# A change to a kernel

A Trainium2 kernel in Tile for eight cores. Each change is traced through the code before it is run; then its result is given, and at the end why.

## The inputs

From the reference program:

~~~python
kernel_name = 'mk_flamingo_gated_d1_seqx_r4_4e4fe0'
~~~

The reference program's inputs, by name, type and shape, before any split over the cores:

~~~text
x: bfloat16 [2, 1024, 256]
ctx_768: bfloat16 [2, 64, 192]
g_xattn: bfloat16 [1]
g_ffn: bfloat16 [1]
L0_xattn_g_x: bfloat16 [256]
L0_xattn_b_x: bfloat16 [256]
L0_xattn_g_c: bfloat16 [192]
L0_xattn_b_c: bfloat16 [192]
L0_xattn_Wq: bfloat16 [256, 1024]
L0_xattn_Wk: bfloat16 [192, 1024]
L0_xattn_Wv: bfloat16 [192, 1024]
L0_xattn_Wo: bfloat16 [1024, 256]
L0_ffn_router_w: bfloat16 [256, 8]
L0_ffn_router_b: bfloat16 [8]
L0_ffn_w1: bfloat16 [8, 256, 512]
L0_ffn_b1: bfloat16 [8, 512]
L0_ffn_w2: bfloat16 [8, 512, 256]
L0_ffn_b2: bfloat16 [8, 256]
L0_ffn_sw1: bfloat16 [2, 256, 512]
L0_ffn_sb1: bfloat16 [2, 512]
L0_ffn_sw2: bfloat16 [2, 512, 256]
L0_ffn_sb2: bfloat16 [2, 256]
~~~

## The kernel

This version passes the check below.

~~~python
import contextlib
import concourse.tile as tile
import concourse.bass as bass
from concourse import mybir
from concourse.libnrt import PhysicalAddress, get_dma_mask_from_physical, logical_to_physical_core_id
BF = mybir.dt.bfloat16
F32 = mybir.dt.float32
A = mybir.AluOpType
AF = mybir.ActivationFunctionType
AX = mybir.AxisListType
EPS = 1e-5
def input_shard_spec():
    return {
        "x": ("core_a", ("core_b", "hbm"), None),
        "ctx_768": ("core_a", None, None),
    }
def kernel(tc, ins, outs):
    nc = tc.nc
    out = outs[0]
    x_d, ctx_d = ins["x"], ins["ctx_768"]
    I = lambda n: ins["L0_xattn_" + n]
    Fi = lambda n: ins["L0_ffn_" + n]
    mm = nc.tensor.matmul
    V, S, G, T = nc.vector, nc.scalar, nc.gpsimd, nc.tensor
    SY = nc.sync
    with tc.sbuf_pool(name="sb", bufs=1) as sb:
        x_sb = sb.tile([128, 2, 256], BF, name="x_sb")
        SY.dma_start(out=x_sb[:], in_=x_d[0].rearrange("(p t) d -> p t d", t=2))
        c_sb = sb.tile([64, 192], BF, name="c_sb")
        S.dma_start(out=c_sb[:], in_=ctx_d[0])
        vx = sb.tile([128, 2, 2], F32, name="vx")
        vc = sb.tile([96, 2, 2], F32, name="vc")
        vcb = sb.tile([96, 2, 2], BF, name="vcb")
        for i in range(2):
            G.dma_start(out=vx[:, i, :], in_=I(("g_x", "b_x")[i])[:].rearrange("(p j) -> p j", j=2))
        wq = sb.tile([128, 2, 1024], BF, name="wq")
        SY.dma_start(out=wq[:], in_=I("Wq").rearrange("(p j) m -> p j m", j=2))
        for i in range(2):
            SY.dma_start(out=vcb[:, i, :], in_=I(("g_c", "b_c")[i])[:].rearrange("(p j) -> p j", j=2))
        wk = sb.tile([96, 2, 1024], BF, name="wk")
        SY.dma_start(out=wk[:], in_=I("Wk").rearrange("(p j) m -> p j m", j=2))
        tgr = sb.tile([128, 2], BF, name="tgr")
        SY.dma_start(out=tgr[:, 0:1], in_=ins["g_xattn"][:].unsqueeze(0).broadcast_to([128, 1]))
        SY.dma_start(out=tgr[:, 1:2], in_=ins["g_ffn"][:].unsqueeze(0).broadcast_to([128, 1]))
        wv = sb.tile([96, 2, 1024], BF, name="wv")
        SY.dma_start(out=wv[:], in_=I("Wv").rearrange("(p j) m -> p j m", j=2))
        wo = sb.tile([128, 8, 256], BF, name="wo")
        for hf in range(2):
            SY.dma_start(out=wo[64 * hf:64 * hf + 64],
                         in_=I("Wo")[512 * hf:512 * hf + 512].rearrange("(q p) d -> p q d", p=64))
        warm = sb.tile([128, 512], BF, name="warm")
        V.memset(warm[:], 0.0)
        epst = sb.tile([128, 2], F32, name="epst")
        V.memset(epst[:, 0:1], EPS * EPS)
        V.memset(epst[:, 1:2], EPS)
        idb = sb.tile([128, 128], BF, name="idb")
        V.memset(idb[:], 1.0)
        G.affine_select(out=idb[:], in_=idb[:], pattern=[[-1, 128]], compare_op=A.is_equal,
                        fill=0.0, base=0, channel_multiplier=1)
        mhalf = sb.tile([128, 2], F32, name="mhalf")
        G.memset(mhalf[:], -0.5)
        iota = sb.tile([128, 8], F32, name="iota")
        G.iota(iota[:], pattern=[[1, 8]], base=0, channel_multiplier=0, allow_small_or_imprecise_dtypes=True)
        blk = sb.tile([128, 128], BF, name="blk")
        V.memset(blk[:], 0.0)
        V.memset(blk[0:64, 0:64], 1.0)
        V.memset(blk[64:128, 64:128], 1.0)
        vB = sb.tile([128, 8, 128], BF, name="vB")
        V.memset(vB[:], 0.0)
        cT = sb.tile([10, 256], BF, name="cT")
        G.memset(cT[:], 1.0)
        every = sb.tile([128, 2, 7, 256], BF, name="every")
        V.memset(every[:, 0], 0.0)
        negm = sb.tile([128, 2, 2, 64], BF, name="negm")
        V.memset(negm[:], 0.0)
        sel0 = sb.tile([128, 8], BF, name="sel0")
        sel = sb.tile([128, 4, 2, 64], BF, name="sel")
        G.tensor_tensor(out=sel0[:], in0=idb[:, 0:8], in1=idb[:, 64:72], op=A.add)
        G.tensor_copy(out=sel[:], in_=sel0[:].rearrange("p (a b) -> p b a", a=2).unsqueeze(3).broadcast_to([128, 4, 2, 64]))
        G.memset(every[:, 1], 0.0)
        S.preload_act_table_set("natural_log_exp_and_others")
        rbb = sb.tile([128, 8], BF, name="rbb")
        SY.dma_start(out=rbb[:], in_=Fi("router_b")[:].unsqueeze(0).broadcast_to([128, 8]))
        rw = sb.tile([128, 2, 8], BF, name="rw")
        SY.dma_start(out=rw[:], in_=Fi("router_w").rearrange("(p j) e -> p j e", j=2))
        b1r = sb.tile([10, 512], BF, name="b1r")
        SY.dma_start(out=b1r[0:2, :], in_=Fi("sb1")[:])
        SY.dma_start(out=b1r[2:10, :], in_=Fi("b1")[:])
        w1s = sb.tile([128, 2, 2, 512], BF, name="w1s")
        SY.dma_start(out=w1s[:], in_=Fi("sw1").rearrange("e (p j) h -> p e j h", j=2))
        b2r = sb.tile([10, 256], BF, name="b2r")
        SY.dma_start(out=b2r[0:8, :], in_=Fi("b2")[:])
        SY.dma_start(out=b2r[8:10, :], in_=Fi("sb2")[:])
        w2s = sb.tile([128, 2, 4, 256], BF, name="w2s")
        SY.dma_start(out=w2s[:], in_=Fi("sw2").rearrange("e (k p) d -> p e k d", p=128))
        w1t, w2t = [], []
        for g in range(4):
            a = sb.tile([128, 2, 2, 512], BF, name=f"w1_{g}")
            b = sb.tile([128, 2, 4, 256], BF, name=f"w2_{g}")
            SY.dma_start(out=a[:], in_=Fi("w1")[2 * g:2 * g + 2].rearrange("e (p j) h -> p e j h", j=2))
            SY.dma_start(out=b[:], in_=Fi("w2")[2 * g:2 * g + 2].rearrange("e (k p) d -> p e k d", p=128))
            w1t.append(a)
            w2t.append(b)
        W1 = lambda e: w1s[:, e] if e < 2 else w1t[(e - 2) // 2][:, e % 2]
        W2 = lambda e: w2s[:, e] if e < 2 else w2t[(e - 2) // 2][:, e % 2]
        def stats(src, dst, nm):
            np_ = src.shape[0]
            st = sb.tile([np_, 6], F32, name=nm + "st")
            V.bn_stats(out=st[:], in_=src)
            V.bn_aggr(out=dst, in_=st[:])
        E = mybir.EngineType
        with tc.psum_pool(name="psA", bufs=1) as ps, contextlib.ExitStack() as order:
            def bank(nm, shape=(128, 512), dt=F32, tag="b", bufs=4):
                return ps.tile(list(shape), dt, name=nm, tag=tag, bufs=bufs)
            def small(nm, shape, dt):
                return ps.tile(list(shape), dt, name=nm, tag="tr", bufs=3)
            idle = [bank("idle", tag="f", bufs=1)]
            def fill(n, cols=128):
                for _ in range(n):
                    mm(idle[-1][:, 0:cols], lhsT=warm[:, 0:128], rhs=warm[:, 0:cols], start=True, stop=True)
            def rstd(mv, scale, eps):
                ln = sb.tile(list(mv.shape), F32, name="ln")
                S.activation(out=ln[:], in_=mv, func=AF.Ln, scale=scale, bias=eps)
                S.activation(out=mv, in_=ln[:], func=AF.Exp, scale=-0.5)
            order.enter_context(tc.manual_schedule(engines={E.PE, E.DVE, E.Activation}))
            fill(8, 512)
            mvx = sb.tile([128, 2, 2], F32, name="mvx")
            mvc = sb.tile([64, 2], F32, name="mvc")
            xn = sb.tile([128, 2, 256], BF, name="xn")
            xnT = sb.tile([128, 2, 256], BF, name="xnT")
            cn = sb.tile([64, 192], BF, name="cn")
            cnT = sb.tile([96, 2, 64], BF, name="cnT")
            stx = sb.tile([128, 2, 6], F32, name="stx")
            def norm_x(t):
                V.tensor_scalar(out=xn[:, t, :], in0=x_sb[:, t, :], scalar1=mvx[:, t, 0:1], scalar2=mvx[:, t, 1:2],
                                op0=A.subtract, op1=A.mult)
            def turn_x(t):
                px = [small("px", [128, 128], BF) for j in range(2)]
                for j in range(2):
                    T.transpose(out=px[j][:], in_=xn[:, t, j::2], identity=idb[:])
                V.tensor_scalar(out=xnT[:, 0, t * 128:(t + 1) * 128], in0=px[0][:],
                                scalar1=vx[:, 0, 0:1], scalar2=vx[:, 1, 0:1], op0=A.mult, op1=A.add)
                S.activation(out=xnT[:, 1, t * 128:(t + 1) * 128], in_=px[1][:], func=AF.Identity,
                             bias=vx[:, 1, 1:2], scale=vx[:, 0, 1:2])
            G.tensor_copy(out=vc[:], in_=vcb[:])
            V.bn_stats(out=stx[:, 0, :], in_=x_sb[:, 0, :])
            V.bn_aggr(out=mvx[:, 0, :], in_=stx[:, 0, :])
            rstd(mvx[:, 0, 1:2], 1.0 + EPS, epst[:, 0:1])
            stats(c_sb[:], mvc[:], "c")
            rstd(mvc[:, 1:2], 1.0, epst[0:64, 1:2])
            V.bn_stats(out=stx[:, 1, :], in_=x_sb[:, 1, :])
            norm_x(0)
            V.bn_aggr(out=mvx[:, 1, :], in_=stx[:, 1, :])
            V.tensor_scalar(out=cn[:], in0=c_sb[:], scalar1=mvc[:, 0:1], scalar2=mvc[:, 1:2],
                            op0=A.subtract, op1=A.mult)
            turn_x(0)
            rstd(mvx[:, 1, 1:2], 1.0 + EPS, epst[:, 0:1])
            qT = sb.tile([128, 8, 256], BF, name="qT")
            kT = sb.tile([128, 8, 64], BF, name="kT")
            def queries(t, half, evac):
                pq = bank("pq", (128, 4, 128))
                for i in range(4):
                    m = half * 4 + i
                    for j in range(2):
                        mm(pq[:, i, :], lhsT=wq[:, j, m * 128:(m + 1) * 128], rhs=xnT[:, j, t * 128:(t + 1) * 128],
                           start=(j == 0), stop=(j == 1))
                for i in range(0, 4, 4 // len(evac)):
                    n = 4 // len(evac)
                    m = half * 4 + i
                    evac[i // n](out=qT[:, m:m + n, t * 128:(t + 1) * 128], in_=pq[:, i:i + n, :])
            def keys():
                pk = bank("pk", (128, 8, 64))
                for m in range(8):
                    for j in range(2):
                        mm(pk[:, m, :], lhsT=wk[:, j, m * 128:(m + 1) * 128], rhs=cnT[:, j, :],
                           start=(j == 0), stop=(j == 1))
                S.copy(out=kT[:], in_=pk[:])
            def values(hh, evac):
                pv = small("pv", [128, 512], F32)
                r = slice(64 * hh, 64 * hh + 64)
                for j in range(2):
                    mm(pv[r, :], lhsT=cnT[:, j, :], rhs=wv[:, j, hh * 512:(hh + 1) * 512], start=(j == 0),
                       stop=(j == 1), tile_position=(0, 64 * hh))
                return lambda: evac(out=vB[r, :, r], in_=pv[r, :].rearrange("p (a b) -> p a b", b=64))
            pc = small("pc", [96, 2, 64], BF)
            for j in range(2):
                T.transpose(out=pc[:, j, :], in_=cn[:, j::2], identity=idb[0:64, 0:64])
            for j in range(2):
                V.tensor_scalar(out=cnT[:, j, :], in0=pc[:, j, :], scalar1=vc[:, 0, j:j + 1],
                                scalar2=vc[:, 1, j:j + 1], op0=A.mult, op1=A.add)
            queries(0, 0, [S.copy])
            norm_x(1)
            queries(0, 1, [V.tensor_copy])
            keys()
            turn_x(1)
            nmT = sb.tile([128, 2, 128], BF, name="nmT")
            aT = sb.tile([128, 2, 2, 4, 128], BF, name="aT")
            oT = sb.tile([128, 2, 4, 256], BF, name="oT")
            oS = sb.tile([128, 2, 2, 4, 2, 64], BF, name="oS")
            psm, pT, pd, po, recs = {}, {}, {}, {}, {}
            def scores(t, parities):
                for s in parities:
                    psm[t, s] = bank("psm", (128, 8, 64))
                for p in range(8):
                    for s in parities:
                        r = slice(64 * s, 64 * s + 64)
                        mm(psm[t, s][:, p, :], lhsT=qT[r, p, t * 128:(t + 1) * 128], rhs=kT[r, p, :],
                           start=True, stop=True, tile_position=(64 * s, 0))
            def row_max(t, s):
                V.tensor_reduce(out=negm[:, t, s, 0:8], in_=psm[t, s][:], axis=AX.X, op=A.max, negate=True)
            def turn_max(t, s, evac):
                pn = small("pn", [64, 128], BF)
                T.transpose(out=pn[:], in_=negm[:, t, s], identity=idb[:])
                evac(out=nmT[64 * s:64 * s + 64, t, :], in_=pn[:])
            def scores_T(t, s):
                pT[t, s] = bank("pT", (128, 4, 128))
                r = slice(64 * s, 64 * s + 64)
                for m in range(4):
                    for hf in range(2):
                        mm(pT[t, s][64 * hf:64 * hf + 64, m, :], lhsT=kT[r, hf * 4 + m, :],
                           rhs=qT[r, hf * 4 + m, t * 128:(t + 1) * 128], start=(m == 0), stop=False,
                           tile_position=(64 * s, 64 * hf), skip_group_check=True)
            def probs(t, s):
                for m in range(4):
                    mm(pT[t, s][:, m, :], lhsT=sel[64 * s:64 * s + 64, m].rearrange("p a b -> p (a b)"),
                       rhs=nmT[64 * s:64 * s + 64, t, :], start=False, stop=(m == 3), tile_position=(64 * s, 0),
                       skip_group_check=True)
            def exps(t, s):
                S.activation(out=aT[:, t, s], in_=pT[t, s][:], func=AF.Exp, scale=0.125)
            def weigh(t, s):
                pd[t, s] = small("pd", [128, 4, 2], F32)
                recs[t, s] = sb.tile([128, 4, 2], F32, name=f"rec{t}{s}")
                for m in range(4):
                    mm(pd[t, s][:, m, :], lhsT=aT[:, t, s, m, :], rhs=blk[:, ::64], start=True, stop=True)
                po[t, s] = small("po", [128, 4, 2, 64], F32)
                for m in range(4):
                    mm(po[t, s][:, m], lhsT=aT[:, t, s, m, :], rhs=vB[:, 2 * m + s, :], start=True, stop=True)
            def invert(t, s):
                V.reciprocal(out=recs[t, s][:], in_=pd[t, s][:])
            def normalize(t, s):
                V.tensor_tensor(out=oS[:, t, s], in0=po[t, s][:],
                                in1=recs[t, s][:].unsqueeze(3).broadcast_to([128, 4, 2, 64]), op=A.mult)
            def turn_rows(t, s, evac):
                pt = small("pt", [128, 4, 128], BF)
                for m in range(4):
                    T.transpose(out=pt[:, m, :], in_=oS[:, t, s, m].rearrange("p a b -> p (a b)"), identity=idb[:])
                evac(out=oT[:, s, :, t * 128:(t + 1) * 128], in_=pt[:])
            x2 = sb.tile([128, 2, 256], F32, name="x2")
            xfT = sb.tile([128, 2, 256], BF, name="xfT")
            mvf = sb.tile([128, 2, 2], F32, name="mvf")
            pw = {}
            def project(t, s):
                if s == 0:
                    pw[t] = bank("pw", (128, 256), tag="f", bufs=1) if t == 0 else small("pw", [128, 256], F32)
                for m in range(4):
                    mm(pw[t][:], lhsT=oT[:, s, m, t * 128:(t + 1) * 128], rhs=wo[:, 2 * m + s, :],
                       start=(s == 0 and m == 0), stop=(s == 1 and m == 3))
            def residual(t):
                V.scalar_tensor_tensor(out=x2[:, t, :], in0=pw[t][:], scalar=tg[:, 0:1], in1=x_sb[:, t, :],
                                       op0=A.mult, op1=A.add)
            def moments(t):
                stats(x2[:, t, :], mvf[:, t, :], f"f{t}")
                V.tensor_scalar(out=mvf[:, t, 1:2], in0=mvf[:, t, 1:2], scalar1=EPS, scalar2=None, op0=A.add)
                G.tensor_tensor(out=mvf[:, t, 1:2], in0=mvf[:, t, 1:2], in1=mhalf[:, 0:1], op=A.pow)
            xfs = {}
            def norm(t):
                xfs[t] = sb.tile([128, 256], BF, name=f"xf{t}")
                V.tensor_scalar(out=xfs[t][:], in0=x2[:, t, :], scalar1=mvf[:, t, 0:1], scalar2=mvf[:, t, 1:2],
                                op0=A.subtract, op1=A.mult)
            def turn_norm(t, evac):
                pf = small("pf", [128, 2, 128], BF)
                for j in range(2):
                    T.transpose(out=pf[:, j, :], in_=xfs[t][:, j::2], identity=idb[:])
                evac(out=xfT[:, :, t * 128:(t + 1) * 128], in_=pf[:])
            tg = sb.tile([128, 2], F32, name="tg")
            htg2 = sb.tile([128, 1], F32, name="htg2")
            gdum = sb.tile([128, 1], F32, name="gdum")
            b1T = sb.tile([128, 4, 10], F32, name="b1T")
            def tanh_gates():
                V.tensor_scalar(out=tg[:], in0=tg[:], scalar1=1.0, scalar2=None, op0=A.add)
                V.reciprocal(out=tg[:], in_=tg[:])
                V.tensor_scalar(out=tg[:], in0=tg[:], scalar1=-2.0, scalar2=1.0, op0=A.mult, op1=A.add)
                V.tensor_scalar(out=htg2[:], in0=tg[:, 1:2], scalar1=0.5, scalar2=None, op0=A.mult)
            scores(0, (0, 1))
            row_max(0, 0)
            row_max(0, 1)
            values(0, S.copy)()
            scores_T(0, 0)
            turn_max(0, 0, S.copy)
            take_v = values(1, S.copy)
            turn_max(0, 1, V.tensor_copy)
            take_v()
            probs(0, 0)
            V.tensor_scalar(out=tg[:], in0=tgr[:], scalar1=40.0, scalar2=None, op0=A.min)
            exps(0, 0)
            S.activation(out=tg[:], in_=tg[:], func=AF.Exp, scale=2.0)
            scores_T(0, 1)
            probs(0, 1)
            exps(0, 1)
            weigh(0, 0)
            queries(1, 0, [S.copy])
            weigh(0, 1)
            for s in range(2):
                invert(0, s)
                normalize(0, s)
            queries(1, 1, [S.copy])
            turn_rows(0, 0, V.tensor_copy)
            tanh_gates()
            turn_rows(0, 1, S.copy)
            scores(1, (0, 1))
            project(0, 0)
            project(0, 1)
            row_max(1, 0)
            row_max(1, 1)
            residual(0)
            stats(x2[:, 0, :], mvf[:, 0, :], "f0")
            scores_T(1, 0)
            turn_max(1, 0, S.copy)
            turn_max(1, 1, S.copy)
            scores_T(1, 1)
            probs(1, 0)
            exps(1, 0)
            rstd(mvf[:, 0, 1:2], 1.0, epst[:, 1:2])
            probs(1, 1)
            exps(1, 1)
            S.activation(out=gdum[:], in_=aT[:, 1, 1, 3, 127:128], func=AF.Gelu)
            pbt = small("pbt", [128, 4, 10], BF)
            for k in range(4):
                T.transpose(out=pbt[:, k, :], in_=b1r[0:10, k * 128:(k + 1) * 128], identity=idb[0:10, 0:10])
            V.tensor_copy(out=b1T[:], in_=pbt[:])
            norm(0)
            idle.append(bank("idle2", tag="f", bufs=1))
            fill(10)
            turn_norm(0, V.tensor_copy)
            acc = sb.tile([128, 2, 256], F32, name="acc")
            outb = sb.tile([128, 2, 256], BF, name="outb")
            comb = sb.tile([128, 2, 8], F32, name="comb")
            with tc.sbuf_pool(name="hb", bufs=6) as hb:
                hs = {}
                def gelu(e, h, ph, ks):
                    for i, k in enumerate(ks):
                        S.activation(out=h[:, k, :], in_=ph[:, i, :], func=AF.Gelu, bias=b1T[:, k, e:e + 1])
                def up(e, t=None):
                    n = 256 if t is None else 128
                    rhs = xfT[:] if t is None else xfT[:, :, t * 128:(t + 1) * 128]
                    hs[e, t] = h = hb.tile([128, 4, n], BF, name="h", tag="h")
                    per = 512 // n
                    for q in range(4 // per):
                        ph = bank("ph", (128, per, n))
                        for i in range(per):
                            k = q * per + i
                            for j in range(2):
                                mm(ph[:, i, :], lhsT=W1(e)[:, j, k * 128:(k + 1) * 128], rhs=rhs[:, j, :],
                                   start=(j == 0), stop=(j == 1))
                        gelu(e, h, ph, range(q * per, q * per + per))
                cbs, rt = {}, {}
                def router(t):
                    pr = small("prt", [128, 8], F32)
                    for j in range(2):
                        mm(pr[:], lhsT=xfT[:, j, t * 128:(t + 1) * 128], rhs=rw[:, j, :], start=(j == 0), stop=(j == 1))
                    gt = sb.tile([128, 8], F32, name=f"gt{t}")
                    V.tensor_tensor(out=gt[:], in0=pr[:], in1=rbb[:], op=A.add)
                    mx = sb.tile([128, 8], F32, name=f"mx{t}")
                    V.max(out=mx[:], in_=gt[:])
                    ix = sb.tile([128, 8], mybir.dt.uint32, name=f"ix{t}")
                    V.max_index(out=ix[:], in_max=mx[:], in_values=gt[:])
                    ixf = sb.tile([128, 2], F32, name=f"ixf{t}")
                    V.tensor_copy(out=ixf[:], in_=ix[:, 0:2])
                    rt[t] = mx, ixf, sb.tile([128, 4], F32, name=f"pe{t}")
                    V.tensor_scalar(out=rt[t][2][:, 0:1], in0=mx[:, 0:1], scalar1=mx[:, 1:2], scalar2=None, op0=A.subtract)
                def squash(t):
                    pe = rt[t][2]
                    S.activation(out=pe[:, 1:2], in_=pe[:, 0:1], func=AF.Tanh, scale=0.5)
                def weights(t):
                    mx, ixf, pe = rt[t]
                    V.tensor_scalar(out=pe[:, 2:3], in0=pe[:, 1:2], scalar1=0.5, scalar2=0.5, op0=A.mult, op1=A.add)
                    V.tensor_scalar(out=pe[:, 3:4], in0=pe[:, 1:2], scalar1=-0.5, scalar2=0.5, op0=A.mult, op1=A.add)
                    o1 = sb.tile([128, 8], F32, name=f"o1{t}")
                    V.tensor_scalar(out=o1[:], in0=iota[:], scalar1=ixf[:, 0:1], scalar2=pe[:, 2:3], op0=A.is_equal, op1=A.mult)
                    o2 = sb.tile([128, 8], F32, name=f"o2{t}")
                    V.tensor_scalar(out=o2[:], in0=iota[:], scalar1=ixf[:, 1:2], scalar2=pe[:, 3:4], op0=A.is_equal, op1=A.mult)
                    V.tensor_tensor(out=o1[:], in0=o1[:], in1=o2[:], op=A.add)
                    V.tensor_scalar(out=comb[:, t, :], in0=o1[:], scalar1=tg[:, 1:2], scalar2=None, op0=A.mult)
                    cbs[t] = cb = sb.tile([128, 8], BF, name=f"cb{t}")
                    V.tensor_scalar(out=cb[:], in0=o1[:], scalar1=2.0, scalar2=None, op0=A.mult)
                def turn_comb(t):
                    pct = small("pct", [8, 128], BF)
                    T.transpose(out=pct[:], in_=cbs[t][:], identity=idb[:])
                    V.tensor_copy(out=cT[0:8, t * 128:(t + 1) * 128], in_=pct[:])
                def shared(t):
                    mm(ysh[:, t, :], lhsT=cT[:, t * 128:(t + 1) * 128], rhs=b2r[:], start=False, stop=True,
                       skip_group_check=True)
                    V.scalar_tensor_tensor(out=acc[:, t, :], in0=ysh[:, t, :], scalar=htg2[:, 0:1], in1=acc[:, t, :],
                                           op0=A.mult, op1=A.add)
                ysh = bank("ysh", (128, 2, 256), tag="f", bufs=1)
                def down(e, to=None):
                    y = ysh if e < 2 else small("y", [128, 2, 256], F32)
                    ts = range(2) if to is None else [to]
                    for t in ts:
                        h = hs[e, to]
                        c0 = t * 128 if to is None else 0
                        for k in range(4):
                            mm(y[:, t, :], lhsT=h[:, k, c0:c0 + 128], rhs=W2(e)[:, k, :],
                               start=(k == 0 and (e > 1 or (e == 0 and t == 0))), stop=(k == 3 and e > 1), skip_group_check=True)
                    for t in ts:
                        if e > 1:
                            dst = outb if e == 9 else acc
                            V.scalar_tensor_tensor(out=dst[:, t, :], in0=y[:, t, :], scalar=comb[:, t, e - 2:e - 1],
                                                   in1=(x2 if e == 2 else acc)[:, t, :], op0=A.mult, op1=A.add)
                weigh(1, 0)
                up(0, 0)
                weigh(1, 1)
                for s in range(2):
                    invert(1, s)
                    normalize(1, s)
                up(1, 0)
                turn_rows(1, 0, V.tensor_copy)
                up(2, 0)
                turn_rows(1, 1, V.tensor_copy)
                router(0)
                down(0, 0)
                project(1, 0)
                project(1, 1)
                up(3, 0)
                squash(0)
                residual(1)
                moments(1)
                down(1, 0)
                weights(0)
                norm(1)
                work = [(e, 0) for e in range(2, 6)] + [(e, 1) for e in range(6)] + [(e, None) for e in range(6, 8)] \
                    + [(e, t) for t in range(2) for e in (8, 9)]
                for i, w in enumerate(work):
                    if i + 2 < len(work):
                        up(*work[i + 2])
                    if w == (3, 0):
                        turn_norm(1, V.tensor_copy)
                    down(*w)
                    if w == (4, 0):
                        turn_comb(0)
                        router(1)
                    if w == (0, 1):
                        shared(0)
                    if w == (0, 1):
                        squash(1)
                        weights(1)
                    if w == (3, 1):
                        turn_comb(1)
                    if w == (4, 1):
                        shared(1)
                order.close()
        out_r = out[:, :, :].flatten().rearrange("(r p t d) -> t p r d", r=8, p=128, t=2)
        with tc.collective(replica_groups=[list(range(8))], shared_outs=[every[:]], sems=2) as cc:
            for arm in tc.SwitchCoreId([mybir.EngineType.Pool], n=128):
                rank = arm.logical % 8
                first = arm.logical - rank
                dst = logical_to_physical_core_id(first)
                pa = PhysicalAddress.from_phys(dst)
                if rank:
                    mask = get_dma_mask_from_physical(arm.pa.phys, dst)
                    for t in range(2):
                        cc.remote_dma(every[:, t, rank - 1, :], outb[:, t, :], remote_sem=cc.sems[t],
                                      pid=pa.pnc, routing_id=pa.rid, dma_engine_mask=mask)
                else:
                    cc.wait_entry_barrier(synchronizes=[every[:]])
                    for t in range(2):
                        inc = sum(get_dma_mask_from_physical(logical_to_physical_core_id(first + r), dst).bit_count()
                                  for r in range(1, 8))
                        cc.wait_inc(cc.sems[t], inc, acquire=[every[:, t]])
        for t in range(2):
            nc.scalar.dma_start(out=out_r[t, :, 0, :], in_=outb[:, t, :])
            nc.sync.dma_start(out=out_r[t, :, 1:8, :], in_=every[:, t])
~~~

## The check

Each version is built for the chip and then run in the instruction-level simulator with its race detector on. The run must end, and the outputs must be finite and agree with the reference within bounds. A version can fail by a data race, a semaphore race, a deadlock, NaN or inf, wrong values, a read of memory that it has not written, or a refusal by the build. The simulator fills memory that was never written with NaN and refuses most reads of bytes that still belong to an earlier tile. Tile gives a tile its slot at its first write; tiles of one tag take their slots in the order in which the code first writes them, while other ready work may be reordered; a deadlock over slots is found when the kernel is built.

## Change 1, to the kernel above

~~~diff
--- before.py
+++ after.py
@@ -426,7 +426,6 @@
                 residual(1)
                 moments(1)
                 down(1, 0)
-                weights(0)
                 norm(1)
                 work = [(e, 0) for e in range(2, 6)] + [(e, 1) for e in range(6)] + [(e, None) for e in range(6, 8)] \
                     + [(e, t) for t in range(2) for e in (8, 9)]
@@ -435,6 +434,7 @@
                         up(*work[i + 2])
                     if w == (3, 0):
                         turn_norm(1, V.tensor_copy)
+                        weights(0)
                     down(*w)
                     if w == (4, 0):
                         turn_comb(0)
~~~

### Trace

1. The diff, hunk by hunk.
 - Hunk 1 removes `weights(0)` between `down(1, 0)` and `norm(1)`. It touches DVE work on `o10`, `o20`, `pe0`, `comb[:, 0, :]` and `cb0`. All are SBUF tiles of pool `sb` with `bufs=1`. No PSUM tag and no explicit semaphore is involved.
 - Hunk 2 adds `weights(0)` inside the `work` loop, under `if w == (3, 0):`, after `turn_norm(1, V.tensor_copy)` and before `down(*w)`.

2. Inputs of the moved call. `weights(0)` reads `rt[0]`, which `router(0)` sets before the loop. It also reads `pe[:, 1:2]`, written by `squash(0)` through `S.activation(out=pe[:, 1:2], ...)`, also before the loop. `iota` and `tg` are written much earlier, `tg` last in `tanh_gates()`. Are any of these overwritten between the old and the new place? `router(1)` makes tiles named with `t=1` (`gt1`, `mx1`, `ix1`, `ixf1`, `pe1`) and runs only at `w == (4, 0)`. The inputs are intact.

3. Outputs, first `cbs[0]`. Who reads it? Only `turn_comb(0)`, called under `if w == (4, 0):`. The list starts `[(e, 0) for e in range(2, 6)]`, so i=0 is (2,0), i=1 is (3,0), i=2 is (4,0), i=3 is (5,0) and i=4 is (0,1). The new call runs at i=1 and `turn_comb(0)` at i=2, so the dictionary entry and the bytes exist in time. No Python KeyError arises.

4. Now `comb[:, 0, :]`. The only writers of `comb` are `V.tensor_scalar(out=comb[:, t, :], in0=o1[:], ...)` in `weights(0)` and `weights(1)`. The reader is in `down`: `scalar=comb[:, t, e - 2:e - 1]`, under `if e > 1:`. Does any call of `down` with e > 1 and t = 0 come before i=1?
 - Before the loop, `down(0, 0)` and `down(1, 0)` have e < 2, so neither reads `comb`.
 - Trip i=0: w=(2,0). `up(*work[2])` is `up(4, 0)`. The test `w == (3, 0)` is false, so `weights(0)` is skipped. Then `down(2, 0)` runs: `ts = [0]`, y is a fresh `small("y", [128, 2, 256], F32)`, four matmuls fill `y[:, 0, :]`, and `V.scalar_tensor_tensor(out=acc[:, 0, :], in0=y[:, 0, :], scalar=comb[:, 0, 0:1], in1=x2[:, 0, :])` is issued.
 - At that point nothing has written `comb[:, 0, 0:1]`.
 - Trip i=1: w=(3,0). `up(5, 0)`, `turn_norm(1, ...)` and `weights(0)` come first, then `down(3, 0)` reads `comb[:, 0, 1:2]`, which is written by then.

5. Could scheduling put the write ahead of the read? `order.enter_context(tc.manual_schedule(engines={E.PE, E.DVE, E.Activation}))` holds until `order.close()`, whose printed place is inside the loop body. Its name suggests that DVE keeps the written order, though its definition is not printed. In any case dependencies are tracked from accesses in trace order: a read traced before the write gives a write-after-read edge, so `weights(0)` must follow the read in `down(2, 0)`. No schedule makes the value available.

6. Where does `order.close()` take effect? It stands at the loop body's indentation, so it runs at the end of trip i=0, after `down(2, 0)` is traced. It therefore cannot change which access is recorded first.

7. Could an earlier value stand in the bytes? `comb = sb.tile([128, 2, 8], F32, name="comb")` is a one-buffer tile with its own name, and there is no memset on it (unlike `vB`, `negm`, `every`). Nothing in the printed lines writes it before trip i=0, so the bytes are those the simulator filled with NaN. The product would carry NaN into `acc[:, 0, :]`, and the later accumulating steps would bring it to `outb[:, 0, :]`. The root is a read of a tile never written.

8. Remaining places. `weights(1)` stays at `w == (0, 1)`, i=4, and the first t=1 read of `comb` is `down(2, 1)` at i=6, so that half is sound. Before `weights(0)` is re-entered the DVE sequence has `turn_norm`'s copy; this uses a `tr` slot, and `weights` takes none, so the order of PSUM slots is unchanged. `norm(1)` now comes straight after `moments(1)` on DVE, with the Pool `pow` on `mvf[:, 1, 1:2]` between them; that is a tracked cross-engine dependency, which Tile's semaphores cover. The operands of `weights(0)` are the same SBUF ones as before.

9. Weighing. The one fault found is certain on every schedule: `down(2, 0)` takes `comb[:, 0, 0:1]` as its per-partition scalar one trip before `weights(0)` first writes it. The read of unwritten memory is met before any NaN reaches an output. The forecast is a failure on a read of never-written memory, with NaN as the second possibility, if the read itself is not refused.

Verdict before the run: it reads memory that it has not written, or goes out of bounds (chance of passing: 2 in 100).

### Result

The version read memory that it had not written, or went out of bounds.

~~~text
concourse.bass_interp.WorkerFailure: Worker process crashed during simulation: 1 (exit code 1), 2 (exit code 1), 3 (exit code 1), 4 (exit code 1), 5 (exit code 1), 6 (exit code 1), 7 (exit code 1), 8 (exit code 1)
Worker 1 raised RuntimeError: Attempt to read data for sbuf tensor comb_511 (id: 73) accessed memory that's uninitialized
(The other workers' errors are in this exception's `raised`, and on stderr.)
~~~

## Trying a fix

Step 4 found this fault. The message names `comb_511`, the tile `comb`, which `down(2, 0)` reads on trip i=0. The line at fault is `weights(0)` under `if w == (3, 0):`. A repair must write `comb[:, 0, :]` before the e=2 add reads it, still inside the loop.

~~~diff
--- before.py
+++ after.py
@@ -433,7 +433,8 @@
                     if i + 2 < len(work):
                         up(*work[i + 2])
+                    if w == (2, 0):
+                        weights(0)
                     if w == (3, 0):
                         turn_norm(1, V.tensor_copy)
-                        weights(0)
                     down(*w)
                     if w == (4, 0):
~~~

`weights(0)` now runs on trip i=0, before `down(2, 0)` reads `comb[:, 0, 0:1]`, and still after `norm(1)`. Its inputs are `iota` and what `router(0)`, `squash(0)` and `tanh_gates()` write, all traced earlier. `norm(1)` now stands before it on DVE and waits for Pool's `pow`, whose own inputs come from `moments(1)` and the earlier memset of `mhalf`, so no cycle arises. No tile, PSUM slot or remote count is added. A second fault hidden by the first is unlikely. Chance of passing: 96 in 100.

The patched version passed the check.

The run confirms that a write of `comb[:, 0, :]` on trip i=0 removes the refused read; the patched version was not run on a chip. The patch cures the fault. It keeps the part of the move that puts `weights(0)` behind `norm(1)`, and so on DVE behind that call's wait for Pool's `pow`. It gives up the place after `turn_norm(1, V.tensor_copy)`, whose copy follows the e=2 add in every version here. The try says that the write must stay inside the loop, but the fault does not ask for that: the old place before the loop also stands ahead of `down(2, 0)`.

## Why change 1 failed

The rule comes from the code and the message: dependency tracking cannot make a value exist for a read written ahead of its only producer. Before the change these lines were protected because `weights(0)` stood before the loop, ahead of each `down` with e > 1.

A chip would be harmed too (not run): leftover SBUF bytes would scale the e=2 output into `acc[:, 0, :]`.

The trace in hindsight. The forecast was right. Step 4 decided it, by running trip i=0 and setting it against i=1.

Step 5 is false in "whose printed place is inside the loop body", and step 6 in "It stands at the loop body's indentation" and "it runs at the end of trip i=0": `order.close()` is indented level with `for i, w in enumerate(work):`, so it runs once, after the last trip. Manual order therefore covers the whole loop. The finding does not depend on this.

The result settles the doubt left in step 9: the read itself was refused, before any NaN was reported.

To carry over. When a producer moves into a conditional trip of an unrolled loop, list everything traced between the old place and the new one, the earlier trips and the earlier lines of the same trip, and check whether any of it reads bytes that only this producer writes, here the per-expert scalar in `comb`.
